# A change to a kernel

A Trainium2 kernel in raw Bass. Each change is traced through the code before it is run; then its result is given, and at the end why.

## The inputs

From the reference program:

~~~python
kernel_name = 'mk_cond_seq_d1_seqx_r4_3995c1'
~~~

The reference program's inputs, by name, type and shape:

~~~text
x: float32 [8, 512, 256]
cond_2048: float32 [8, 512]
mask_BxS_ff1: float32 [8, 512]
L0_cond_norm_w: float32 [256]
L0_cond_norm_b: float32 [256]
L0_cond_q_w: float32 [256, 256]
L0_cond_q_b: float32 [256]
L0_cond_k_w: float32 [256, 256]
L0_cond_k_b: float32 [256]
L0_cond_v_w: float32 [256, 256]
L0_cond_v_b: float32 [256]
L0_cond_emb_w: float32 [512, 512]
L0_cond_emb_b: float32 [512]
L0_cond_sb_norm_w: float32 [256]
L0_cond_sb_norm_b: float32 [256]
L0_cond_out_w: float32 [256, 256]
L0_cond_out_b: float32 [256]
~~~

## The kernel

This version passes the check below. Parts that the changes do not touch are left out, as marked.

~~~python
from contextlib import ExitStack
import concourse.bass as bass
from concourse import mybir
F32 = mybir.dt.float32
BF16 = mybir.dt.bfloat16
ALU = mybir.AluOpType
ACT = mybir.ActivationFunctionType
AXIS_X = mybir.AxisListType.X
P = 128
B, T, D = 8, 512, 256
HEADS = 16
HD = D // HEADS
TE = 512
EPS = 1e-5
MASKED = 1000000.0
CH = T // P
KD = D // P
KE = TE // P
GH = 4
NG = HEADS // GH
GC = GH * HD
STEPS = NG * CH
UNITS = STEPS * GH
MAX_LEAD = 6
P_SLOTS = 4
ST_BANKS = 2
MX_BANKS = 3
JOB_BANKS = 2
PARTS = 3
ROWS_PROD = 6 * HD
ROWS_MASK = ROWS_PROD + PARTS
ROWS_ALL = ROWS_MASK + 2
VW = 32
X_DMAS = 2
WEIGHT_DMAS = 2 * KD + 2 + 2
EMB_DMAS = 6
ROW_DMAS = 7
TWO_ONES = 1.0 + 0x3F80 / 2 ** 23
MID, END = range(2)
JOBS = [
# ... lines 41 to 46 left out
EARLIER = {("proj", 1): 7, ("vproj", 1): 8, ("proj", 2): 9}
TURN_STEP = 4
EMBEDDING_STEP = 11
WARM_FIRST = {4: 4, 7: 6, 9: 2}
WARM_LAST = {0: 24, 8: 10}
X_STAT = [(0, 1), (0, 3), (1, 0), (1, 1), (1, 3)]
Y_STAT = [(3, 2), (3, 3), (4, 2), (4, 3), (5, 1)]
def jobs_at(b, step, place):
    if step < 0:
        b, step = b - 1, step + STEPS
    moved = EARLIER if isinstance(b, int) and b == -1 else {}
    return [(n, b) for n, j in enumerate(JOBS) if (moved.get(j[2:4], j[0]), j[1]) == (step, place)]
def bank_of(unit, banks):
    return unit % banks if unit < UNITS - 1 else 1
def bank_before(unit, banks):
    return next(v for v in range(unit - 1, unit - UNITS, -1) if bank_of(v % UNITS, banks) == bank_of(unit, banks))
def exists(batch):
    return not isinstance(batch, int) or 0 <= batch < B
def job_exists(kind, i, db, b):
    if kind == "cturn" and i == NG:
        return exists(b + 1)
    return exists(b + db)
def wait(engine, semaphore, count):
    if not isinstance(count, int) or count > 0:
        engine.wait_ge(semaphore, count)
def wait_apart(engine, met, semaphore, count):
    if not isinstance(count, int):
        engine.wait_ge(met, 1)
    wait(engine, semaphore, count)
def attention_layer(nc, x, cond, mask, norm_w, norm_b, q_w, q_b, k_w, k_b, v_w, v_b,
                    emb_w, emb_b, sb_w, sb_b, out_w, out_b, out):
    with ExitStack() as ctx:
        def sb(name, shape, dt=F32):
            return ctx.enter_context(nc.sbuf_tensor(name, shape, dt))
        def psum(name, shape, dt=F32):
            return ctx.enter_context(nc.psum_tensor(name, shape, dt))
        def sem(name):
            return ctx.enter_context(nc.semaphore(name))
# ... lines 85 to 97 left out
        exponent = sb("exponent", [P, CH])
# ... lines 99 to 110 left out
        mask_col = sb("mask_col", [P, CH, B])
        mask_now = sb("mask_now", [P, CH])
        warm_in = sb("warm_in", [P, T], BF16)
        x_in = sb("x_in", [P, CH, D])
        spacer = sb("spacer", [P, 1])
        x_stats = sb("x_stats", [P, CH, 6])
        x_mv = sb("x_mv", [P, CH, 2])
# ... lines 118 to 125 left out
        q_rows = sb("q_rows", [P, NG, GH, T], BF16)
        k_rows = sb("k_rows", [P, NG, GH, T], BF16)
        negmax = sb("negmax", [P, 2, GH * CH])
        max_parts = sb("max_parts", [GH * CH, 2, 2, P], BF16)
# ... lines 130 to 147 left out
        st_ps = [psum(f"st_ps{i}", [P, T]) for i in range(ST_BANKS)]
        mx_ps = [psum(f"mx_ps{i}", [P, T]) for i in range(MX_BANKS)]
        pv_ps = psum("pv_ps", [P, T])
        job_ps = [psum(f"job_ps{i}", [P, T]) for i in range(JOB_BANKS)]
        qk_dram = nc.dram_tensor("qk_dram", (NG, PARTS, HD, 2 * GH, T), BF16, kind="Internal").ap()
        mask_dram = nc.dram_tensor("mask_dram", (B, PARTS, T), BF16, kind="Internal").ap()
# ... lines 154 to 160 left out
        parts_saved = [sem(f"parts_saved{i}") for i in range(PARTS)]
        rows_filled = [sem(f"rows_filled{i}") for i in range(NG)]
        max_filled = [sem(f"max_filled{i}") for i in range(NG)]
        out_saved = sem("out_saved")
        warm_ready = sem("warm_ready")
        consts_ready = sem("consts_ready")
        q_preset = sem("q_preset")
        k_preset = sem("k_preset")
        tanh_ready = sem("tanh_ready")
        mask_turned = sem("mask_turned")
        mask_col_ready = sem("mask_col_ready")
# ... lines 172 to 181 left out
        max_ready = sem("max_ready")
        st_ready = sem("st_ready")
        pv_done = sem("pv_done")
        turned = {k: sem(f"{k}_done") for k in ("proj", "yturn", "cturn", "xturn", "hturn", "outp", "vproj")}
        max_done = sem("max_done")
# ... lines 187 to 200 left out
        x_stat_ready = sem("x_stat_ready")
        x_rstd_ready = sem("x_rstd_ready")
# ... lines 203 to 214 left out
        def batch_of(view, batch):
            return view[bass.ds(batch, 1)].rearrange("a p c f -> (a p) c f")
        def emptied(kind, i, batch):
            if kind == "proj":
                return part0_ready, NG * batch + i + 1
            if kind == "yturn":
                return y_ready, NG * batch + i + 1
            if kind == "cturn":
                return max_split, NG * batch + i + 1
            of = {"xturn": xt_ready, "vproj": v_plain_ready, "hturn": h_lin_ready, "outp": out_ready}[kind]
            return of, 2 * batch + i + 1
        def bank_freed(at, b):
            for back in range(at - JOB_BANKS, at - 2 * len(JOBS), -JOB_BANKS):
                _, _, kind, i, db = JOBS[back % len(JOBS)]
                loop_b = b + back // len(JOBS)
                if isinstance(loop_b, int) and loop_b < -1:
                    return None
                if job_exists(kind, i, db, loop_b):
                    return emptied(kind, i, loop_b + db)
            return None
        def run(engine, body, stop=B - 1):
            for b in (-1, 0, 1):
                body(b)
            with engine.Fori(2, stop) as b:
                body(b)
            for b in range(stop, B + 1):
                body(b)
        block = ctx.enter_context(nc.Block())
        @block.tensor
        def _(pe):
            def keep_warm(ps, count):
                for _ in range(count):
                    pe.matmul(ps[:, :], warm_in[:, 0:P], warm_in[:, :], start=True, stop=True)
            pe.wait_ge(warm_ready, 1)
            keep_warm(pv_ps, 8)
            pe.wait_ge(consts_ready, 1)
            pe.wait_ge(mask_loaded, 16)
            for c in range(CH):
# ... lines 253 to 255 left out
            def turn_cond():
                pe.wait_ge(silu_ready, 1)
                for k in range(KE):
                    mm = pe.transpose(st_ps[1][:, k * B:(k + 1) * B], cond_silu[:, k * P:(k + 1) * P], ident[0:B, 0:B])
                mm.then_inc(cond_turned, 1)
            def embedding(m):
                if m == 0:
                    pe.wait_ge(cond_ready, 1)
                    pe.wait_ge(emb_loaded, EMB_DMAS * 16)
                    pe.wait_ge(part0_ready, NG - 1)
                for k in range(KE):
                    mm = pe.matmul(job_ps[0][:, m * B:(m + 1) * B], w_e[:, k, m * P:(m + 1) * P], cond_t[:, k, :],
                                   start=(k == 0), stop=(k == KE - 1))
                mm.then_inc(emb_ready, 1)
            def max_unit(b, t, h):
                ahead = t + MAX_LEAD
                mb, step = (b, ahead) if ahead < STEPS else (b + 1, ahead - STEPS)
                if not exists(mb):
                    return
                g, c = step // CH, step % CH
                if c == 0 and h == 0:
                    pe.wait_ge(rows_filled[g], ROW_DMAS * 16 * (mb + 1))
                u = GH * step + h
                wait(pe, max_done, UNITS * mb + bank_before(u, MX_BANKS) + 1)
                pe.matmul(mx_ps[bank_of(u, MX_BANKS)][:, :], q_rows[0:ROWS_MASK, g, h, c * P:(c + 1) * P],
                          k_rows[0:ROWS_MASK, g, h, :], start=True, stop=True).then_inc(max_ready, 1)
            def st_unit(b, t, h):
                if not exists(b):
                    return
                g, c = t // CH, t % CH
                if c == 0 and h == 0:
                    pe.wait_ge(max_filled[g], 2 * 16 * (b + 1))
                    if isinstance(b, int) and b == 0 and g == 0:
                        pe.wait_ge(mask_col_ready, 1)
                        pe.wait_ge(cond_ready, 1)
                u = GH * t + h
                wait(pe, exp_done, UNITS * b + bank_before(u, ST_BANKS) + 1)
                pe.matmul(st_ps[bank_of(u, ST_BANKS)][:, :], k_rows[0:ROWS_ALL, g, h, c * P:(c + 1) * P],
                          q_rows[0:ROWS_ALL, g, h, :], start=True, stop=True).then_inc(st_ready, 1)
            def pv_step(b, t):
                b, t = (b, t - 1) if t else (b - 1, STEPS - 1)
                if not exists(b):
                    return
                g, c = t // CH, t % CH
                if c == 0:
                    pe.wait_ge(v_ready, NG * b + g + 1)
                    wait(pe, yt_ready, NG * b + g)
                pe.wait_ge(exp_done, UNITS * b + GH * (t + 1))
                for h in range(GH):
                    mm = pe.matmul(pv_ps[VW * h:VW * (h + 1), :], v_rows[:, c, g * GH + h, :], probs[:, t % P_SLOTS, h, :],
                                   start=(c == 0), stop=(c == CH - 1), tile_position=(0, VW * h), skip_group_check=True)
                mm.then_inc(pv_done, 1)
            def job(at, b):
                _, _, kind, i, db = JOBS[at]
                if not job_exists(kind, i, db, b):
                    return
                ps, d = job_ps[at % JOB_BANKS], b + db
                freed = bank_freed(at, b)
                if isinstance(b, int) and b == 0 and at == JOB_BANKS:
                    pe.wait_ge(setup_done, 1)
                if freed:
                    wait(pe, *freed)
                if kind == "proj":
                    if isinstance(d, int) and d == 0 and i == 0:
                        pe.wait_ge(weights_loaded, WEIGHT_DMAS * 16)
                    pe.wait_ge(xt_ready, KD * (d + 1))
                    for k in range(KD):
                        mm = pe.matmul(ps[:, :], w_qk[:, k, i, :], x_norm_t[:, k, :], start=(k == 0), stop=(k == KD - 1))
                elif kind == "vproj":
                    pe.wait_ge(xt_ready, KD * (d + 1))
                    for c in range(2):
                        tok = (2 * i + c) * P
                        for k in range(KD):
                            mm = pe.matmul(ps[:, c * D:(c + 1) * D], x_norm_t[:, k, tok:tok + P], w_v[:, k, :],
                                           start=(k == 0), stop=(k == KD - 1))
                elif kind == "xturn":
                    pe.wait_ge(x_norm_ready, CH * (d + 1))
                    for c in range(CH):
                        mm = pe.transpose(ps[:, c * P:(c + 1) * P], x_norm[:, c, i * P:(i + 1) * P], ident[:, :])
                elif kind == "cturn":
                    pe.wait_ge(max_done, GH * CH * (NG * d + i + 1))
                    mm = pe.transpose(ps[0:GH * CH, 0:P], negmax[:, i % 2, :], ident[:, :])
                elif kind == "yturn":
                    pe.wait_ge(yt_ready, NG * d + i + 1)
                    for c in range(CH):
                        mm = pe.transpose(ps[:, c * P:(c + 1) * P], y_t[:, c * P:(c + 1) * P], ident[:, :])
                elif kind == "hturn":
                    pe.wait_ge(y_norm_ready, CH * (d + 1))
                    for c in range(CH):
                        mm = pe.transpose(ps[:, c * P:(c + 1) * P], y_norm[:, c, i * P:(i + 1) * P], ident[:, :])
                else:
                    pe.wait_ge(h_ready, KD * (d + 1))
                    for c in range(2):
                        tok = (2 * i + c) * P
                        for k in range(KD):
                            mm = pe.matmul(ps[:, c * D:(c + 1) * D], h_t[:, k, tok:tok + P], w_o[:, k, :],
                                           start=(k == 0), stop=(k == KD - 1))
                mm.then_inc(turned[kind], 1)
            def body(b):
                for t in range(STEPS):
                    for h in range(GH):
                        if h == GH // 2:
                            pv_step(b, t)
                            for n, at_b in jobs_at(b, t, MID):
                                job(n, at_b)
                        max_unit(b, t, h)
                        st_unit(b, t, h)
                        if isinstance(b, int) and b == -1 and t + MAX_LEAD >= STEPS:
                            keep_warm(pv_ps, 1)
                    for n, at_b in jobs_at(b, t, END):
                        job(n, at_b)
                    if isinstance(b, int) and b == -1 and t == TURN_STEP:
                        turn_cond()
                    if isinstance(b, int) and b == -1 and 0 <= t - EMBEDDING_STEP < 2 * KD:
                        embedding(t - EMBEDDING_STEP)
                    if isinstance(b, int) and b == -1 and t in WARM_FIRST:
                        keep_warm(pv_ps, WARM_FIRST[t])
                    if isinstance(b, int) and b == B and t in WARM_LAST:
                        keep_warm(mx_ps[0], WARM_LAST[t])
            run(pe, body)
        @block.scalar
        def _(act):
            act.wait_ge(cond_loaded, 16)
            act.activation(cond_tanh[:, :], cond_in[:, :], ACT.Tanh, scale=0.5).then_inc(tanh_ready, 1)
            act.wait_ge(norm_loaded, 2 * 16)
            def exp_unit(b, t, h):
                if not exists(b):
                    return
                u = GH * t + h
                if h == 0:
                    wait(act, pv_done, STEPS * b + t - P_SLOTS + 1)
                act.wait_ge(st_ready, UNITS * b + u + 1)
                act.activation(probs[:, t % P_SLOTS, h, :], st_ps[bank_of(u, ST_BANKS)][:, :], ACT.Exp).then_inc(exp_done, 1)
            def read_job(at, b, half):
                _, _, kind, i, db = JOBS[at]
# ... lines 391 to 393 left out
                if kind == "proj" and half == 1:
                    wait(act, parts_saved[0], 16 * (NG * d + i))
                    act.activation(qk_parts[:, 0, :], ps[:, :], ACT.Identity,
                                   bias=qkb_col[:, i:i + 1]).then_inc(part0_ready, 1)
# ... lines 398 to 402 left out
                elif kind == "proj":
                    act.wait_ge(turned["proj"], NG * d + i + 1)
                    wait(act, rest_ready, NG * d + i)
                    act.activation(qk_full[:, :], ps[:, :], ACT.Identity, bias=qkb_col[:, i:i + 1])
                elif kind == "xturn":
                    act.wait_ge(turned["xturn"], KD * d + i + 1)
                    wait(act, turned["proj"], NG * d)
                    act.activation(x_norm_t[:, i, :], ps[:, :], ACT.Identity, bias=nb_col[:, i:i + 1],
                                   scale=nw_col[:, i:i + 1]).then_inc(xt_ready, 1)
                elif kind == "vproj":
                    act.wait_ge(turned["vproj"], 2 * d + i + 1)
                    wait(act, v_biased_ready, NG * d)
                    act.copy(v_plain[:, 2 * i:2 * i + 2, :], ps[:, :].rearrange("p (c f) -> p c f", f=D)
                             ).then_inc(v_plain_ready, 1)
                elif kind == "hturn":
                    act.wait_ge(turned["hturn"], KD * d + i + 1)
                    act.wait_ge(mod_ready, d + 1)
                    wait(act, h_ready, KD * d)
                    act.activation(h_tanh[:, i, :], ps[:, :], ACT.Tanh, bias=mod_now[:, 1, i:i + 1],
                                   scale=mod_now[:, 0, i:i + 1])
                elif kind == "cturn":
                    g = i % NG
                    act.wait_ge(max_split, NG * d + i + 1)
                    for part in range(2):
                        act.dma_start(
                            q_rows[ROWS_MASK + part:ROWS_MASK + part + 1, g, :, :].rearrange(
                                "p h (c t) -> p (h c) t", t=P),
                            max_parts[:, i % 2, part:part + 1, :]).then_inc(max_filled[g], 16)
            def yt_copy(b, t):
                n = t // CH - 1
                b, g = (b, n) if n >= 0 else (b - 1, NG - 1)
                if not exists(b):
                    return
                act.wait_ge(pv_done, STEPS * b + CH * (g + 1))
                wait(act, turned["yturn"], NG * b + g)
                act.copy(y_t[:, :], pv_ps[:, :]).then_inc(yt_ready, 1)
            def body(b):
                for t in range(STEPS):
                    exp_unit(b, t, 0)
                    exp_unit(b, t, 1)
                    for n, at_b in jobs_at(b, t - 1, END):
                        read_job(n, at_b, 1)
                    if t % CH == 0:
                        yt_copy(b, t)
                    for n, at_b in jobs_at(b, t, MID):
                        if JOBS[n][2] != "cturn":
                            read_job(n, at_b, 0)
                    exp_unit(b, t, 2)
                    exp_unit(b, t, 3)
                    for n, at_b in jobs_at(b, t, MID):
                        read_job(n, at_b, 0 if JOBS[n][2] == "cturn" else 1)
                    for n, at_b in jobs_at(b, t, END):
                        read_job(n, at_b, 0)
            run(act, body)
        @block.vector
        def _(dve):
            dve.memset(warm_in[:, :].bitcast(F32), 0.0).then_inc(warm_ready, 1)
            dve.memset(k_rows[ROWS_PROD:P, 0:NG // 2, :, :].bitcast(F32), TWO_ONES)
            def mask_rows():
                dve.wait_ge(mask_loaded, 16)
                dve.tensor_scalar(mask_bias[:, :], mask_in[:, :], -1.0, MASKED, ALU.add, ALU.mult).then_inc(setup_chain, 1)
                dve.wait_ge(setup_chain, 2)
                dve.tensor_copy(mask_parts[:, 0, :], mask_bias[:, :]).then_inc(setup_chain, 1)
                dve.wait_ge(setup_chain, 3)
                dve.tensor_tensor(mask_rest[:, 0, :], mask_bias[:, :], mask_parts[:, 0, :], ALU.subtract).then_inc(setup_chain, 1)
                dve.wait_ge(setup_chain, 4)
                dve.tensor_copy(mask_parts[:, 1, :], mask_rest[:, 0, :]).then_inc(setup_chain, 1)
                dve.wait_ge(setup_chain, 5)
                dve.tensor_tensor(mask_rest[:, 1, :], mask_rest[:, 0, :], mask_parts[:, 1, :], ALU.subtract).then_inc(setup_chain, 1)
                dve.wait_ge(setup_chain, 6)
                dve.tensor_copy(mask_parts[:, 2, :], mask_rest[:, 1, :]).then_inc(maskp_ready, 1)
                dve.memset(k_rows[ROWS_PROD:P, NG // 2:NG, :, :].bitcast(F32), TWO_ONES).then_inc(k_preset, 1)
            def silu_of_cond():
                dve.wait_ge(tanh_ready, 1)
                dve.scalar_tensor_tensor(cond_tanh[:, :], cond_tanh[:, :], 1.0, cond_in[:, :], ALU.add, ALU.mult
                                         ).then_inc(setup_chain, 1)
                dve.wait_ge(setup_chain, 1)
                dve.tensor_scalar(cond_silu[:, :], cond_tanh[:, :], 0.5, None, ALU.mult).then_inc(silu_ready, 1)
                dve.wait_ge(mask_turned, 1)
                dve.tensor_copy(mask_col[:, :, :], st_ps[0][:, 0:CH * B].rearrange("p (c b) -> p c b", b=B)
                                ).then_inc(mask_col_ready, 1)
            def embedding():
                dve.wait_ge(emb_ready, 2 * KD)
                for m in range(2 * KD):
                    dve.tensor_scalar(emb_t[:, m, :], job_ps[0][:, m * B:(m + 1) * B], eb_col[:, m:m + 1],
                                      1.0 if m < KD else 0.0, ALU.add, ALU.add).then_inc(setup_chain, 1)
                dve.wait_ge(setup_chain, 6 + 2 * KD)
                for k in range(KD):
                    dve.tensor_scalar(mod_full[:, 0, k, :], emb_t[:, k, :], sbw_col[:, k:k + 1], None, ALU.mult)
                    dve.scalar_tensor_tensor(mod_full[:, 1, k, :], emb_t[:, k, :], sbb_col[:, k:k + 1], emb_t[:, KD + k, :],
                                             ALU.mult, ALU.add).then_inc(setup_chain, 1)
                dve.wait_ge(setup_chain, 6 + 3 * KD)
                dve.tensor_scalar(mod_half[:, :, :, :], mod_full[:, :, :, :], 0.5, None, ALU.mult).then_inc(setup_done, 1)
            def max_unit(b, t, h):
                ahead = t + MAX_LEAD
                mb, step = (b, ahead) if ahead < STEPS else (b + 1, ahead - STEPS)
                if not exists(mb):
                    return
                g, c = step // CH, step % CH
                if c == 0 and h == 0:
                    wait(dve, turned["cturn"], NG * mb + g - 1)
                dve.wait_ge(max_ready, UNITS * mb + GH * step + h + 1)
                dve.tensor_reduce(negmax[:, g % 2, h * CH + c:h * CH + c + 1], mx_ps[bank_of(GH * step + h, MX_BANKS)][:, :],
                                  AXIS_X, ALU.max, negate=True).then_inc(max_done, 1)
            def stats(src, raw, c):
                dve.bn_stats(raw[:, c, :], src[:, c, :]).then_inc(bn_ready, 1)
            def moments(raw, mv, negmean, vareps, ready, nth):
                dve.wait_ge(bn_ready, 2 * CH * nth + CH)
                dve.memset(spacer[:, :], 0.0)
                for c in range(CH):
                    dve.bn_aggr(mv[:, c, :], raw[:, c, :]).then_inc(bn_ready, 1)
                dve.wait_ge(bn_ready, 2 * CH * (nth + 1))
                dve.tensor_scalar(negmean[:, :], mv[:, :, 0], -1.0, None, ALU.mult)
                dve.tensor_scalar(vareps[:, :], mv[:, :, 1], EPS, None, ALU.add).then_inc(ready, 1)
            def half_norm(src, dst, negmean, rstd, rstd_ready, norm_ready, d):
                dve.wait_ge(rstd_ready, d + 1)
                for c in range(CH // 2, CH):
                    dve.tensor_scalar(dst[:, c, :], src[:, c, :], negmean[:, c:c + 1], rstd[:, c:c + 1],
                                      ALU.add, ALU.mult).then_inc(norm_ready, 1)
            def split_max(at, b):
# ... lines 523 to 526 left out
                dve.wait_ge(turned["cturn"], n + 1)
                if not isinstance(b, int) or n >= 2:
                    lap, slot = (b, i - 2) if i >= 2 else (b - 1, i - 2 + NG)
                    dve.wait_ge(max_filled[slot], 2 * 16 * (lap + 1))
                dve.tensor_copy(max_parts[:, i % 2, 0, :], ps[0:GH * CH, 0:P]).then_inc(split_chain, 1)
                dve.wait_ge(split_chain, n + 1)
                dve.tensor_tensor(max_parts[:, i % 2, 1, :], ps[0:GH * CH, 0:P], max_parts[:, i % 2, 0, :],
                                  ALU.subtract).then_inc(max_split, 1)
            def read_job(at, b):
                _, _, kind, i, db = JOBS[at]
                if not job_exists(kind, i, db, b):
                    return
                ps, d = job_ps[at % JOB_BANKS], b + db
                if kind == "yturn":
                    by_head = ps[:, :].rearrange("p (c h w) -> p c h w", h=GH, w=VW)
                    dve.wait_ge(turned["yturn"], NG * d + i + 1)
                    wait(dve, y_ready, NG * d + i)
                    dve.reciprocal(y_recip[:, :, :], by_head[:, :, :, HD]).then_inc(recip_ready, 1)
                    dve.wait_ge(recip_ready, NG * d + i + 1)
                    wait(dve, y_norm_ready, CH * d)
                    dve.tensor_tensor(y[:, :, i * GC:(i + 1) * GC].rearrange("p c (h l) -> p c h l", l=HD),
                                      by_head[:, :, :, 0:HD],
                                      y_recip[:, :, :].unsqueeze(3).broadcast_to((P, CH, GH, HD)),
                                      ALU.mult).then_inc(y_ready, 1)
                elif kind == "outp":
                    dve.wait_ge(turned["outp"], 2 * d + i + 1)
                    dve.wait_ge(res_ready, d + 1)
                    wait(dve, out_saved, 2 * 16 * d)
                    dve.tensor_tensor(out_sb[:, 2 * i:2 * i + 2, :], ps[:, :].rearrange("p (c f) -> p c f", f=D),
                                      x_res[:, 2 * i:2 * i + 2, :], ALU.add).then_inc(out_ready, 1)
            def late_job(at, b):
                _, _, kind, i, db = JOBS[at]
                if not job_exists(kind, i, db, b):
# ... lines 560 to 597 left out
            def body(b):
                for t in range(STEPS):
                    for h in range(GH):
                        max_unit(b, t, h)
                        if h == 0:
                            for n, at_b in jobs_at(b, t - 1, END):
                                read_job(n, at_b)
                        if h == 1:
                            for n, at_b in jobs_at(b, t, MID):
                                if JOBS[n][2] == "cturn":
                                    split_max(n, at_b)
                            for n, at_b in jobs_at(b, t - 2, END):
                                late_job(n, at_b)
                        x_stat(b, t, h)
                        y_stat(b, t, h)
                    if t == 1 and isinstance(b, int) and b == -1:
                        silu_of_cond()
                        mask_rows()
                    if t == TURN_STEP and isinstance(b, int) and b == -1:
                        dve.wait_ge(cond_turned, 1)
                        dve.tensor_copy(cond_t[:, :, :], st_ps[1][:, 0:KE * B].rearrange("p (k b) -> p k b", b=B)).then_inc(cond_ready, 1)
                    if t == 0 and isinstance(b, int) and b == 0:
                        embedding()
            def nth_stats(b, which):
                if not isinstance(b, int):
                    return 2 * b + which
                return sum(exists(i + 1) + exists(i - 1) for i in range(-1, b)) + (which if exists(b + 1) else 0)
            run(dve, body)
        @block.gpsimd
        def _(pool):
            pool.memset(ident[:, :], 1.0).then_inc(pool_chain, 1)
            pool.memset(exponent[:, :], -0.5)
            pool.wait_ge(pool_chain, 1)
            pool.affine_select(ident[:, :], ident[:, :], pattern=[[-1, P]], compare_op=ALU.is_equal, fill=0.0,
                               base=0, channel_multiplier=1).then_inc(consts_ready, 1)
            pool.wait_ge(consts_ready, 1)
            pool.memset(q_rows[ROWS_PROD:P, :, :, :].bitcast(F32), TWO_ONES).then_inc(q_preset, 1)
            pool.wait_ge(q_preset, 1)
            def presets():
                pool.memset(v_rows[:, :, :, :], 0.0).then_inc(pool_chain, 1)
                pool.wait_ge(pool_chain, 2)
                pool.memset(v_rows[:, :, :, HD:HD + 1], 1.0).then_inc(pool_chain, 1)
                pool.wait_ge(pool_chain, 3)
            def norm(src, dst, negmean, vareps, rstd, stat_ready, rstd_ready, norm_ready, d, chunks):
                pool.wait_ge(stat_ready, d + 1)
                pool.tensor_tensor(rstd[:, :], vareps[:, :], exponent[:, :], ALU.pow).then_inc(rstd_ready, 1)
                wait_apart(pool, consts_ready, rstd_ready, d + 1)
                for c in range(chunks):
                    pool.tensor_scalar(dst[:, c, :], src[:, c, :], negmean[:, c:c + 1], rstd[:, c:c + 1],
                                       ALU.add, ALU.mult).then_inc(norm_ready, 1)
            def take_rest(b, i, db):
                if not exists(b + db):
                    return
                n = NG * (b + db) + i
                pool.wait_ge(part0_ready, n + 1)
                wait(pool, part1_ready, n)
                wait(pool, part2_ready, n)
                pool.tensor_tensor(qk_rest[:, :], qk_full[:, :], qk_parts[:, 0, :], ALU.subtract).then_inc(rest_ready, 1)
            def take_part2(b, i, db):
                if not exists(b + db):
                    return
                n = NG * (b + db) + i
                pool.wait_ge(part1_ready, n + 1)
                wait(pool, parts_saved[2], 16 * n)
                pool.tensor_tensor(qk_parts[:, 2, :], qk_rest[:, :], qk_parts[:, 1, :], ALU.subtract).then_inc(part2_ready, 1)
            def values(b, g):
# ... lines 664 to 677 left out
            def body(b):
                if exists(b + 1):
                    wait(pool, turned["xturn"], KD * (b + 1))
                    norm(x_in, x_norm, x_negmean, x_vareps, x_rstd, x_stat_ready, x_rstd_ready, x_norm_ready, b + 1,
                         CH // 2 if isinstance(b, int) and b == -1 else CH)
                if isinstance(b, int) and b == -1:
                    presets()
                take_rest(b, 3, 0)
                take_part2(b, 3, 0)
                if exists(b - 1):
                    wait(pool, turned["hturn"], KD * (b - 1))
                    norm(y, y_norm, y_negmean, y_vareps, y_rstd, y_stat_ready, y_rstd_ready, y_norm_ready, b - 1,
                         CH // 2 if isinstance(b, int) and b == B else CH)
                    wait(pool, h_lin_ready, KD * (b - 1))
                    if isinstance(b, int) and b == 1:
                        pool.wait_ge(setup_done, 1)
                    pool.tensor_copy(mod_now[:, :, :], mod_half[:, :, :, bass.ds(b - 1, 1)].rearrange("p a k b -> p a (k b)")
                                     ).then_inc(mod_ready, 1)
                values(b, 3)
                if exists(b + 1):
                    if isinstance(b, int) and b == -1:
                        pool.wait_ge(mask_col_ready, 1)
                    wait_apart(pool, consts_ready, v_ready, NG * (b + 1))
                    pool.tensor_copy(mask_now[:, :], mask_col[:, :, bass.ds(b + 1, 1)].rearrange("p c b -> p (c b)")
                                     ).then_inc(now_ready, 1)
                take_rest(b, 0, 1)
                take_part2(b, 0, 1)
                if exists(b - 1):
                    pool.wait_ge(res_loaded, 16 * b)
                    pool.tensor_tensor(x_res[:, :, :], x_res[:, :, :],
                                       ob_row[:, :].unsqueeze(1).broadcast_to((P, CH, D)), ALU.add).then_inc(res_ready, 1)
                take_rest(b, 1, 1)
                take_part2(b, 1, 1)
                if exists(b + 1):
                    pool.wait_ge(now_ready, b + 2)
                values(b + 1, 0)
                take_rest(b, 2, 1)
                take_part2(b, 2, 1)
                values(b + 1, 1)
                values(b + 1, 2)
            run(pool, body)
        @block.sync
        def _(sp):
            for c in range(X_DMAS):
                sp.dma_start(x_in[:, 2 * c:2 * c + 2, :], batch_of(x_dram, 0)[:, 2 * c:2 * c + 2, :]).then_inc(x_loaded, 16)
            with nc.allow_non_contiguous_dma(reason="small vectors, once"):
                for dst, src in ((nb_col, norm_b), (nw_col, norm_w)):
                    sp.dma_start(dst[:, :], src.rearrange("(k p) -> p k", p=P)).then_inc(norm_loaded, 16)
                sp.dma_start(cond_in[:, :], cond[:, :]).then_inc(cond_loaded, 16)
                sp.dma_start(mask_in[:, :], mask[:, :]).then_inc(mask_loaded, 16)
                loads = [(w_qk[:, k, :, n * GC:(n + 1) * GC], w[k * P:(k + 1) * P, :].rearrange("p (g c) -> p g c", c=GC))
                         for k in range(KD) for n, w in enumerate((q_w, k_w))]
# ... lines 730 to 734 left out
                for dst, src in loads:
                    sp.dma_start(dst, src).then_inc(weights_loaded, 16)
                loads = [(sbw_col[:, :], sb_w.rearrange("(k p) -> p k", p=P)),
                         (sbb_col[:, :], sb_b.rearrange("(k p) -> p k", p=P)),
# ... lines 739 to 743 left out
                for dst, src in loads:
                    sp.dma_start(dst, src).then_inc(emb_loaded, 16)
            sp.wait_ge(maskp_ready, 1)
            sp.dma_start(mask_dram[:, :, :], mask_parts[:, :, :]).then_inc(mask_saved, 16)
            sp.wait_ge(mask_saved, 16)
            sp.wait_ge(q_preset, 1)
            sp.wait_ge(k_preset, 1)
            def spread(b, i, db):
                d = b + db
                if not exists(d):
                    return
                n = NG * d + i
                q_src, k_src = (qk_dram[i, :, :, m * GH:(m + 1) * GH, :].rearrange("s l h t -> s l (h t)") for m in range(2))
                def save(part, ready):
                    sp.wait_ge(ready, n + 1)
                    sp.dma_start(qk_dram[i, part].rearrange("l h t -> h l t"), qk_parts[:, part, :]
                                 ).then_inc(parts_saved[part], 16)
                def fill(part):
                    sp.wait_ge(parts_saved[part], 16 * (n + 1))
                    first, count = (0, 3, 5)[part], PARTS - part
                    sp.dma_start(k_rows[first * HD:(first + count) * HD, i, :, :].rearrange("p h t -> p (h t)"),
                                 k_src[part:part + 1].broadcast_to((count, HD, GH * T))).then_inc(rows_filled[i], 16)
                    first, count = (5, 3, 0)[part], part + 1
                    sp.dma_start(q_rows[first * HD:(first + count) * HD, i, :, :].rearrange("p h t -> p (h t)"),
                                 q_src[0:count]).then_inc(rows_filled[i], 16)
                save(0, part0_ready)
                sp.dma_start(k_rows[ROWS_PROD:ROWS_MASK, i, :, :],
                             mask_dram[bass.ds(d, 1)].rearrange("a s t -> (a s) t").unsqueeze(1).broadcast_to(
                                 (PARTS, GH, T))).then_inc(rows_filled[i], 16)
                save(1, part1_ready)
                save(2, part2_ready)
                fill(0)
                fill(1)
                fill(2)
            def body(b):
                if exists(b - 1):
                    wait_apart(sp, maskp_ready, out_ready, 2 * (b - 1))
                    sp.dma_start(x_res[:, :, :], batch_of(x_dram, b - 1)).then_inc(res_loaded, 16)
                spread(b, 3, 0)
                spread(b, 0, 1)
                if exists(b + 2):
                    wait_apart(sp, maskp_ready, x_norm_ready, CH * (b + 2))
                    for c in range(X_DMAS):
                        sp.dma_start(x_in[:, 2 * c:2 * c + 2, :], batch_of(x_dram, b + 2)[:, 2 * c:2 * c + 2, :]
                                     ).then_inc(x_loaded, 16)
                spread(b, 1, 1)
                for i in range(2):
                    if exists(b - 1):
                        wait_apart(sp, maskp_ready, out_ready, 2 * (b - 1) + i + 1)
                        sp.dma_start(batch_of(out_dram, b - 1)[:, 2 * i:2 * i + 2, :], out_sb[:, 2 * i:2 * i + 2, :]
                                     ).then_inc(out_saved, 16)
                    if i == 0:
                        spread(b, 2, 1)
            run(sp, body, B - 2)
            sp.wait_ge(out_saved, 2 * 16 * B)
_INS = ["x", "cond_2048", "mask_BxS_ff1", "L0_cond_norm_w", "L0_cond_norm_b", "L0_cond_q_w", "L0_cond_q_b",
        "L0_cond_k_w", "L0_cond_k_b", "L0_cond_v_w", "L0_cond_v_b", "L0_cond_emb_w", "L0_cond_emb_b",
        "L0_cond_sb_norm_w", "L0_cond_sb_norm_b", "L0_cond_out_w", "L0_cond_out_b"]
def kernel(**inputs):
# ... lines 803 to 808 left out
    for name in _INS:
        a = _np.ascontiguousarray(inputs[name])
        arrays[f"in_{name}"] = a
        args.append(nc.dram_tensor(f"in_{name}", a.shape, _mybir.dt.from_np(a.dtype), kind="ExternalInput").ap())
    args.append(nc.dram_tensor("out_0", (B, T, D), F32, kind="ExternalOutput").ap())
# ... lines 814 to 817 left out
~~~

## The check

Each version is built for the chip and then run in the instruction-level simulator with its race detector on. The run must end, and the outputs must be finite and agree with the reference within bounds. A version can fail by a data race, a semaphore race, a deadlock, NaN or inf, wrong values, a read of memory that it has not written, or a refusal by the build. The simulator fills memory that was never written with NaN and refuses most reads of bytes that still belong to an earlier tile.

## Change 1, to the kernel above

~~~diff
--- before.py
+++ after.py
@@ -27,14 +27,22 @@
 MX_BANKS = 3
 JOB_BANKS = 2
 PARTS = 3
-ROWS_PROD = 6 * HD
-ROWS_MASK = ROWS_PROD + PARTS
-ROWS_ALL = ROWS_MASK + 2
+HALF = 64
+MAIN = 3 * HD
+MASK_AT = MAIN
+MAX_AT = MASK_AT + PARTS
+MAIN_ALL = MAX_AT + 2
+MAIN_BASE = (0, HALF)
+REST_BASE = (MAIN_ALL, HALF - MAIN)
+ROWS_ALL = (MAIN_ALL + MAIN, HALF + MAIN_ALL)
+ORDER = (0, 2, 1, 3)
 VW = 32
 X_DMAS = 2
 WEIGHT_DMAS = 2 * KD + 2 + 2
 EMB_DMAS = 6
-ROW_DMAS = 7
+ROW_DMAS = 14
+MAX_DMAS = 4
+PRESET_DMAS = 6
 TWO_ONES = 1.0 + 0x3F80 / 2 ** 23
 MID, END = range(2)
 JOBS = [
@@ -111,6 +119,8 @@
         mask_col = sb("mask_col", [P, CH, B])
         mask_now = sb("mask_now", [P, CH])
         warm_in = sb("warm_in", [P, T], BF16)
+        ones_in = sb("ones_in", [HD, 2 * T], BF16)
+        zeros_in = sb("zeros_in", [HD, 2 * T], BF16)
         x_in = sb("x_in", [P, CH, D])
         spacer = sb("spacer", [P, 1])
         x_stats = sb("x_stats", [P, CH, 6])
@@ -164,8 +174,8 @@
         out_saved = sem("out_saved")
         warm_ready = sem("warm_ready")
         consts_ready = sem("consts_ready")
-        q_preset = sem("q_preset")
-        k_preset = sem("k_preset")
+        ones_ready = sem("ones_ready")
+        rows_preset = sem("rows_preset")
         tanh_ready = sem("tanh_ready")
         mask_turned = sem("mask_turned")
         mask_col_ready = sem("mask_col_ready")
@@ -267,31 +277,37 @@
                     mm = pe.matmul(job_ps[0][:, m * B:(m + 1) * B], w_e[:, k, m * P:(m + 1) * P], cond_t[:, k, :],
                                    start=(k == 0), stop=(k == KE - 1))
                 mm.then_inc(emb_ready, 1)
-            def max_unit(b, t, h):
+            def max_pair(b, t, j):
                 ahead = t + MAX_LEAD
                 mb, step = (b, ahead) if ahead < STEPS else (b + 1, ahead - STEPS)
                 if not exists(mb):
                     return
                 g, c = step // CH, step % CH
-                if c == 0 and h == 0:
+                if c == 0 and j == 0:
                     pe.wait_ge(rows_filled[g], ROW_DMAS * 16 * (mb + 1))
-                u = GH * step + h
-                wait(pe, max_done, UNITS * mb + bank_before(u, MX_BANKS) + 1)
-                pe.matmul(mx_ps[bank_of(u, MX_BANKS)][:, :], q_rows[0:ROWS_MASK, g, h, c * P:(c + 1) * P],
-                          k_rows[0:ROWS_MASK, g, h, :], start=True, stop=True).then_inc(max_ready, 1)
-            def st_unit(b, t, h):
+                u = GH * step + j
+                freed = max(bank_before(u, MX_BANKS), bank_before(u + 1, MX_BANKS))
+                wait(pe, max_done, UNITS * mb + freed + 1)
+                for half in range(2):
+                    h, base = ORDER[j + half], MAIN_BASE[half]
+                    pe.matmul(mx_ps[bank_of(u + half, MX_BANKS)][:, :],
+                              q_rows[base:base + MAX_AT, g, h, c * P:(c + 1) * P],
+                              k_rows[base:base + MAX_AT, g, h, :], start=True, stop=True,
+                              tile_position=(base, 0)).then_inc(max_ready, 1)
+            def st_unit(b, t, j):
                 if not exists(b):
                     return
                 g, c = t // CH, t % CH
-                if c == 0 and h == 0:
-                    pe.wait_ge(max_filled[g], 2 * 16 * (b + 1))
+                if c == 0 and j == 0:
+                    pe.wait_ge(max_filled[g], MAX_DMAS * 16 * (b + 1))
                     if isinstance(b, int) and b == 0 and g == 0:
                         pe.wait_ge(mask_col_ready, 1)
                         pe.wait_ge(cond_ready, 1)
-                u = GH * t + h
+                u, h = GH * t + j, ORDER[j]
+                rows = ROWS_ALL[h // 2]
                 wait(pe, exp_done, UNITS * b + bank_before(u, ST_BANKS) + 1)
-                pe.matmul(st_ps[bank_of(u, ST_BANKS)][:, :], k_rows[0:ROWS_ALL, g, h, c * P:(c + 1) * P],
-                          q_rows[0:ROWS_ALL, g, h, :], start=True, stop=True).then_inc(st_ready, 1)
+                pe.matmul(st_ps[bank_of(u, ST_BANKS)][:, :], k_rows[0:rows, g, h, c * P:(c + 1) * P],
+                          q_rows[0:rows, g, h, :], start=True, stop=True).then_inc(st_ready, 1)
             def pv_step(b, t):
                 b, t = (b, t - 1) if t else (b - 1, STEPS - 1)
                 if not exists(b):
@@ -353,13 +369,14 @@
                 mm.then_inc(turned[kind], 1)
             def body(b):
                 for t in range(STEPS):
-                    for h in range(GH):
-                        if h == GH // 2:
+                    for j in range(GH):
+                        if j == GH // 2:
                             pv_step(b, t)
                             for n, at_b in jobs_at(b, t, MID):
                                 job(n, at_b)
-                        max_unit(b, t, h)
-                        st_unit(b, t, h)
+                        if j % 2 == 0:
+                            max_pair(b, t, j)
+                        st_unit(b, t, j)
                         if isinstance(b, int) and b == -1 and t + MAX_LEAD >= STEPS:
                             keep_warm(pv_ps, 1)
                     for n, at_b in jobs_at(b, t, END):
@@ -375,14 +392,23 @@
             run(pe, body)
         @block.scalar
         def _(act):
+            act.wait_ge(ones_ready, 2)
+            for side, at, count in ((q_rows, MASK_AT, PARTS), (k_rows, MAX_AT, 2)):
+                for half in range(2):
+                    act.dma_start(side[MAIN_BASE[half] + at:MAIN_BASE[half] + at + count, :, 2 * half:2 * half + 2, :]
+                                  .rearrange("p g h t -> p g (h t)"),
+                                  ones_in[0:count, :].unsqueeze(1).broadcast_to((count, NG, 2 * T))).then_inc(rows_preset, 16)
+            for side in (q_rows, k_rows):
+                act.dma_start(side[0:HD, :, 2:4, :].rearrange("p g h t -> p g (h t)"),
+                              zeros_in[:, :].unsqueeze(1).broadcast_to((HD, NG, 2 * T))).then_inc(rows_preset, 16)
             act.wait_ge(cond_loaded, 16)
             act.activation(cond_tanh[:, :], cond_in[:, :], ACT.Tanh, scale=0.5).then_inc(tanh_ready, 1)
             act.wait_ge(norm_loaded, 2 * 16)
-            def exp_unit(b, t, h):
+            def exp_unit(b, t, j):
                 if not exists(b):
                     return
-                u = GH * t + h
-                if h == 0:
+                u, h = GH * t + j, ORDER[j]
+                if j == 0:
                     wait(act, pv_done, STEPS * b + t - P_SLOTS + 1)
                 act.wait_ge(st_ready, UNITS * b + u + 1)
                 act.activation(probs[:, t % P_SLOTS, h, :], st_ps[bank_of(u, ST_BANKS)][:, :], ACT.Exp).then_inc(exp_done, 1)
@@ -424,10 +450,13 @@
                     g = i % NG
                     act.wait_ge(max_split, NG * d + i + 1)
                     for part in range(2):
-                        act.dma_start(
-                            q_rows[ROWS_MASK + part:ROWS_MASK + part + 1, g, :, :].rearrange(
-                                "p h (c t) -> p (h c) t", t=P),
-                            max_parts[:, i % 2, part:part + 1, :]).then_inc(max_filled[g], 16)
+                        for half in range(2):
+                            row = MAIN_BASE[half] + MAX_AT + part
+                            act.dma_start(
+                                q_rows[row:row + 1, g, 2 * half:2 * half + 2, :].rearrange(
+                                    "p h (c t) -> p (h c) t", t=P),
+                                max_parts[2 * CH * half:2 * CH * (half + 1), i % 2, part:part + 1, :]
+                            ).then_inc(max_filled[g], 16)
             def yt_copy(b, t):
                 n = t // CH - 1
                 b, g = (b, n) if n >= 0 else (b - 1, NG - 1)
@@ -457,7 +486,8 @@
         @block.vector
         def _(dve):
             dve.memset(warm_in[:, :].bitcast(F32), 0.0).then_inc(warm_ready, 1)
-            dve.memset(k_rows[ROWS_PROD:P, 0:NG // 2, :, :].bitcast(F32), TWO_ONES)
+            dve.memset(ones_in[:, :].bitcast(F32), TWO_ONES).then_inc(ones_ready, 1)
+            dve.memset(zeros_in[:, :].bitcast(F32), 0.0).then_inc(ones_ready, 1)
             def mask_rows():
                 dve.wait_ge(mask_loaded, 16)
                 dve.tensor_scalar(mask_bias[:, :], mask_in[:, :], -1.0, MASKED, ALU.add, ALU.mult).then_inc(setup_chain, 1)
@@ -471,7 +501,6 @@
                 dve.tensor_tensor(mask_rest[:, 1, :], mask_rest[:, 0, :], mask_parts[:, 1, :], ALU.subtract).then_inc(setup_chain, 1)
                 dve.wait_ge(setup_chain, 6)
                 dve.tensor_copy(mask_parts[:, 2, :], mask_rest[:, 1, :]).then_inc(maskp_ready, 1)
-                dve.memset(k_rows[ROWS_PROD:P, NG // 2:NG, :, :].bitcast(F32), TWO_ONES).then_inc(k_preset, 1)
             def silu_of_cond():
                 dve.wait_ge(tanh_ready, 1)
                 dve.scalar_tensor_tensor(cond_tanh[:, :], cond_tanh[:, :], 1.0, cond_in[:, :], ALU.add, ALU.mult
@@ -493,16 +522,16 @@
                                              ALU.mult, ALU.add).then_inc(setup_chain, 1)
                 dve.wait_ge(setup_chain, 6 + 3 * KD)
                 dve.tensor_scalar(mod_half[:, :, :, :], mod_full[:, :, :, :], 0.5, None, ALU.mult).then_inc(setup_done, 1)
-            def max_unit(b, t, h):
+            def max_unit(b, t, j):
                 ahead = t + MAX_LEAD
                 mb, step = (b, ahead) if ahead < STEPS else (b + 1, ahead - STEPS)
                 if not exists(mb):
                     return
-                g, c = step // CH, step % CH
-                if c == 0 and h == 0:
+                g, c, h = step // CH, step % CH, ORDER[j]
+                if c == 0 and j == 0:
                     wait(dve, turned["cturn"], NG * mb + g - 1)
-                dve.wait_ge(max_ready, UNITS * mb + GH * step + h + 1)
-                dve.tensor_reduce(negmax[:, g % 2, h * CH + c:h * CH + c + 1], mx_ps[bank_of(GH * step + h, MX_BANKS)][:, :],
+                dve.wait_ge(max_ready, UNITS * mb + GH * step + j + 1)
+                dve.tensor_reduce(negmax[:, g % 2, h * CH + c:h * CH + c + 1], mx_ps[bank_of(GH * step + j, MX_BANKS)][:, :],
                                   AXIS_X, ALU.max, negate=True).then_inc(max_done, 1)
             def stats(src, raw, c):
                 dve.bn_stats(raw[:, c, :], src[:, c, :]).then_inc(bn_ready, 1)
@@ -527,7 +556,7 @@
                 dve.wait_ge(turned["cturn"], n + 1)
                 if not isinstance(b, int) or n >= 2:
                     lap, slot = (b, i - 2) if i >= 2 else (b - 1, i - 2 + NG)
-                    dve.wait_ge(max_filled[slot], 2 * 16 * (lap + 1))
+                    dve.wait_ge(max_filled[slot], MAX_DMAS * 16 * (lap + 1))
                 dve.tensor_copy(max_parts[:, i % 2, 0, :], ps[0:GH * CH, 0:P]).then_inc(split_chain, 1)
                 dve.wait_ge(split_chain, n + 1)
                 dve.tensor_tensor(max_parts[:, i % 2, 1, :], ps[0:GH * CH, 0:P], max_parts[:, i % 2, 0, :],
@@ -630,9 +659,6 @@
             pool.wait_ge(pool_chain, 1)
             pool.affine_select(ident[:, :], ident[:, :], pattern=[[-1, P]], compare_op=ALU.is_equal, fill=0.0,
                                base=0, channel_multiplier=1).then_inc(consts_ready, 1)
-            pool.wait_ge(consts_ready, 1)
-            pool.memset(q_rows[ROWS_PROD:P, :, :, :].bitcast(F32), TWO_ONES).then_inc(q_preset, 1)
-            pool.wait_ge(q_preset, 1)
             def presets():
                 pool.memset(v_rows[:, :, :, :], 0.0).then_inc(pool_chain, 1)
                 pool.wait_ge(pool_chain, 2)
@@ -746,8 +772,7 @@
             sp.wait_ge(maskp_ready, 1)
             sp.dma_start(mask_dram[:, :, :], mask_parts[:, :, :]).then_inc(mask_saved, 16)
             sp.wait_ge(mask_saved, 16)
-            sp.wait_ge(q_preset, 1)
-            sp.wait_ge(k_preset, 1)
+            sp.wait_ge(rows_preset, PRESET_DMAS * 16)
             def spread(b, i, db):
                 d = b + db
                 if not exists(d):
@@ -758,23 +783,35 @@
                     sp.wait_ge(ready, n + 1)
                     sp.dma_start(qk_dram[i, part].rearrange("l h t -> h l t"), qk_parts[:, part, :]
                                  ).then_inc(parts_saved[part], 16)
-                def fill(part):
-                    sp.wait_ge(parts_saved[part], 16 * (n + 1))
-                    first, count = (0, 3, 5)[part], PARTS - part
-                    sp.dma_start(k_rows[first * HD:(first + count) * HD, i, :, :].rearrange("p h t -> p (h t)"),
-                                 k_src[part:part + 1].broadcast_to((count, HD, GH * T))).then_inc(rows_filled[i], 16)
-                    first, count = (5, 3, 0)[part], part + 1
-                    sp.dma_start(q_rows[first * HD:(first + count) * HD, i, :, :].rearrange("p h t -> p (h t)"),
-                                 q_src[0:count]).then_inc(rows_filled[i], 16)
+                def fill(side, half, first, count, source):
+                    sp.dma_start(side[first:first + count, i, 2 * half:2 * half + 2, :].rearrange("p h t -> p (h t)"),
+                                 source).then_inc(rows_filled[i], 16)
+                def of(side_at, half):
+                    at = side_at * GH + 2 * half
+                    return qk_dram[i, :, :, at:at + 2, :].rearrange("s l h t -> l s (h t)")
                 save(0, part0_ready)
-                sp.dma_start(k_rows[ROWS_PROD:ROWS_MASK, i, :, :],
-                             mask_dram[bass.ds(d, 1)].rearrange("a s t -> (a s) t").unsqueeze(1).broadcast_to(
-                                 (PARTS, GH, T))).then_inc(rows_filled[i], 16)
+                for half in range(2):
+                    row = MAIN_BASE[half] + MASK_AT
+                    sp.dma_start(k_rows[row:row + PARTS, i, 2 * half:2 * half + 2, :],
+                                 mask_dram[bass.ds(d, 1)].rearrange("a s t -> (a s) t").unsqueeze(1).broadcast_to(
+                                     (PARTS, 2, T))).then_inc(rows_filled[i], 16)
                 save(1, part1_ready)
                 save(2, part2_ready)
-                fill(0)
-                fill(1)
-                fill(2)
+                sp.wait_ge(parts_saved[0], 16 * (n + 1))
+                for half in range(2):
+                    main = MAIN_BASE[half]
+                    fill(q_rows, half, main, 2 * HD, of(0, half)[:, 0:1].broadcast_to((HD, 2, 2 * T)))
+                    fill(k_rows, half, main + 2 * HD, HD, of(1, half)[:, 0])
+                sp.wait_ge(parts_saved[1], 16 * (n + 1))
+                for half in range(2):
+                    main = MAIN_BASE[half]
+                    fill(k_rows, half, main, 2 * HD, of(1, half)[:, 0:2])
+                    fill(q_rows, half, main + 2 * HD, HD, of(0, half)[:, 1])
+                sp.wait_ge(parts_saved[2], 16 * (n + 1))
+                for half in range(2):
+                    rest = REST_BASE[half]
+                    fill(k_rows, half, rest, MAIN, of(1, half)[:, 0:PARTS])
+                    fill(q_rows, half, rest, MAIN, of(0, half)[:, ::-1])
             def body(b):
                 if exists(b - 1):
                     wait_apart(sp, maskp_ready, out_ready, 2 * (b - 1))
~~~

### Trace

1. Hunks in order.
- Constants: `MAIN`=48, `MASK_AT`=48, `MAX_AT`=51, `MAIN_ALL`=53, `MAIN_BASE`=(0,64), `REST_BASE`=(53,16), `ROWS_ALL`=(101,117), `ORDER`=(0,2,1,3), `ROW_DMAS`=14, `MAX_DMAS`=4, `PRESET_DMAS`=6.
- `ones_in`, `zeros_in`: SBUF, 2 KiB per partition each.
- `q_preset`, `k_preset` replaced by `ones_ready`, `rows_preset`.
- PE: `max_pair` issues two 51-row matmuls with `tile_position=(base, 0)`; `st_unit` reads 101 or 117 rows; body calls pairs at j=0,2.
- ACT: six preset DMAs; `exp_unit` reordered; four max-row DMAs per group.
- DVE: memsets of `ones_in`, `zeros_in`; `k_rows` memsets removed; `max_unit` reordered; `split_max` count changed.
- Pool: `wait_ge(consts_ready, 1)`, the `q_rows` memset and `wait_ge(q_preset, 1)` removed.
- SP: waits `rows_preset`; `spread` fills per half.

2. Row layout. Heads 0,1: main 0..47, mask 48..50, max 51..52, rest 53..100, so 101 rows. Heads 2,3: zeros 0..15, rest 16..63, main 64..111, mask 112..114, max 115..116, so 117 rows. There is no hole and no overlap. Every row below `ROWS_ALL` has a writer.

3. Do the products still match? `of` gives `l s (h t)`, so 32 rows run as 2l+s. Main: q holds q0 twice while k holds k0,k1; the next 16 rows hold q1 and k0. Rest: k holds k0,k1,k2, and q under `[:, ::-1]` holds q2,q1,q0. The sum is k0q0+k1q0+k0q1+k0q2+k1q1+k2q0, the old six terms. The max uses three terms only, but it is a shift that the ones column of `v_rows` normalises away. The reversed slice is on a DRAM source; whether the builder takes it is not stated by the Trainium skill.

4. Presets. `TWO_ONES` has bits 0x3F803F80, a pair of bf16 ones. Q mask rows and K max rows get ones; rows 0..15 of heads 2,3 get zeros. The DMA shapes are [3,4,1024], [2,4,1024] and [16,4,1024] on both sides. Four plus two gives 6, and SP waits for 96, the full total. ACT waits `ones_ready` at 2, the DVE memset of `zeros_in`. PE reads come after `rows_filled`, whose DMAs SP issues after that 96. Ordered.

5. Counts. `spread` issues 2 mask fills plus 4+4+4, which is 14. `cturn` issues 2 parts times 2 halves, which is 4, matching both `MAX_DMAS` waits. Max parts: `negmax` column h*4+c becomes partition h*4+c; half 0 sends 0..7, half 1 sends 8..15, [8,1,128] into [1,8,128]. Both sides hold 1024 elements in the same order.

6. Can the two row tiles meet in one bank? Pair (0,1) uses banks 0,1; (2,3) uses 2,0; a middle pair (30,31) uses 0,1; the last pair (62,63) uses 2,1. `freed` is -1, then 0, then 28 for unit 30, and 61 for unit 62. Each wait covers the later of both previous users, since DVE reduces in unit order. The Trainium skill's page on PSUM warns about different row tiles in one bank; here the banks always differ. K=51 at bases 0 and 64 fits 64-row tiles, and operand starts agree with `tile_position`. Two `then_inc(max_ready, 1)` come from matmuls which, by the skill's TensorE page, complete in program order.

7. Could the earlier second matmul of a pair lock PE? At j=0 it needs unit u-2 reduced, which is j=2 of the previous step. DVE reaches that after `split_max` for that step's MID job, which PE issues before its own j=2 pair. At j=2 it needs this step's j=0 unit, reduced before `read_job`. The printed waits form no cycle; `late_job`, `x_stat` and `y_stat` are partly left out.

8. Refills against older reads. The mask fill still follows `save(0, part0_ready)`, and `part0_ready` comes from ACT after its exps of the earlier steps. The proj placement in `JOBS` is left out, but refills start at the same point as before. The max DMAs write rows 51,52 and 115,116, while `max_pair` reads only up to `base+MAX_AT`. No new conflict appears.

9. Pool block. What did the removed waits cover? The surviving order is:
`pool.memset(ident[:, :], 1.0).then_inc(pool_chain, 1)`
`pool.memset(exponent[:, :], -0.5)`
`pool.wait_ge(pool_chain, 1)`
`pool.affine_select(...).then_inc(consts_ready, 1)`
`exponent` has no increment of its own. `pool_chain` at 1 is met by the memset in front of it, so it says nothing about `exponent`. Formerly `wait_ge(consts_ready, 1)` and `wait_ge(q_preset, 1)` followed, each met by an instruction after the `exponent` memset. Both are gone.

10. Who reads `exponent` first? In the body at b=-1, `wait(pool, turned["xturn"], 0)` emits nothing. `norm` then does `pool.wait_ge(stat_ready, 1)` and `tensor_tensor(rstd, vareps, exponent, ALU.pow)`. `wait_apart` comes after that read and, with int b, does not emit the `consts_ready` wait anyway. `presets()` with its `pool_chain` waits also comes after it.

11. Is there an order through another engine? `x_stat_ready` comes from DVE `moments`. The `X_STAT` places end at (1,3), before `silu_of_cond()` at the end of t=1; only there does DVE wait `mask_turned`, which hangs on PE's `consts_ready` wait. `max_unit` at b=-1 is absent before t=10. The body of `x_stat` is left out, but `moments` as printed waits only `bn_ready`, and its inputs are x loads. No printed chain leads from the `exponent` memset to `x_stat_ready`.

12. Does same-engine Pool order close it? The Trainium skill's GPSIMD page says that consecutive Pool instructions are no barrier between cores; for [P, CH] elementwise work each core reads its own partitions, so the chip hazard is slight. The kernel nevertheless waits on other such pairs in Pool, among them: `ident` memset to `affine_select`, `v_rows` memset to memset, `rstd` write to read. A detector that orders accesses by semaphores has nothing for `exponent`. A detector excusing same-queue order would let it through.

13. Other waits lost. `ident` is read by PE, behind its own `consts_ready` wait. `k_preset` protected only `k_rows`, now under `rows_preset`. `presets()` needs `pool_chain` 2, then 3, unchanged.

14. Weighing. Layout, counts, banks and DMA ordering hold. The one gap is the write of `exponent` and its first read by the `pow`, left without a semaphore once the two Pool waits went. It is met early, on every schedule, if the detector demands a wait within Pool. Smaller doubts are the `::-1` slice and the 4 KiB of SBUF, whose total cannot be formed. The forecast is a data race on `exponent`.

Verdict before the run: it fails with a data race (chance of passing: 36 in 100).

### Result

The version failed with a data race.

~~~text
RaceCondition: Single-core race (core 0)
READ(exponent) without proper synchronization with prior op WRITE(exponent) which is Pool instruction #6, but this READ is only synchronized with Pool instructions through #5.
Prior Instruction I-4336 :  PL Memset out=[dt.float32@exponent_set:[[4, 128], [1, 4]]] mode=Const constant=3204448256 
Current Instruction I-4340 :  PL TensorTensor wait:S[x_stat_ready]>=1 out=[dt.float32@x_rstd_set:[[4, 128], [1, 4]]] in=[dt.float32@x_vareps_set:[[4, 128], [1, 4]], dt.float32@exponent_set:[[4, 128], [1, 4]]] op=AluOpType.pow  update:S[x_rstd_ready]++1
~~~

## Trying a fix

Steps 9 and 10 found this: Pool instruction #6 (I-4336) sets `exponent`, and the `pow` (I-4340) is covered only through #5, the `ident` memset. The removed `pool.wait_ge(consts_ready, 1)` is the fault; restoring it alone covers #6, with no count changed.

~~~diff
--- before.py
+++ after.py
@@ -660,4 +660,5 @@
             pool.affine_select(ident[:, :], ident[:, :], pattern=[[-1, P]], compare_op=ALU.is_equal, fill=0.0,
                                base=0, channel_multiplier=1).then_inc(consts_ready, 1)
+            pool.wait_ge(consts_ready, 1)
             def presets():
                 pool.memset(v_rows[:, :, :, :], 0.0).then_inc(pool_chain, 1)
~~~

The wait is met by `affine_select`, which follows the `exponent` memset in Pool, so the `pow` is covered past #6. The accepted kernel held the same wait. No count or space changes, and no cycle arises, since `affine_select` needs only Pool's own `pool_chain`. What remains is a second fault that the early stop hid, in the row fills, the reversed slice at run time or the paired matmuls; the trace found none there. Chance of passing: 85 in 100.

The patched version passed the check.

The pass confirms that the restored wait closes the race on `exponent` and that no second fault shows; the patched version was not run on a chip. For the checker the patch is a cure. It holds Pool until `affine_select` is done, though the `pow` does not read `ident`. Placing the `exponent` memset ahead of the `ident` memset is another place to mend; no run tested it.

## Why change 1 failed

The rule behind the message is that a Pool read needs a wait that reaches its Pool producer, or an explicit drain between the two; queue order does not count. Before the change, either of the two removed waits reached past the `exponent` memset, because the instruction that met it was issued later in Pool.

On a chip the pair looks harmless. Both accesses are fp32 [128, 4] operands from partition 0, so each core reads the 16 partitions it wrote itself; the GPSIMD page's hazard is a read of partitions that a different core wrote. The DVE statistics also lie between them. This was not run on a chip.

The trace in hindsight. The forecast was right, and by the true cause. Step 9 decided it: "`pool_chain` at 1 is met by the memset in front of it". Steps 10 and 11 then found the first reader and no printed path through another engine.

Step 7 is false for two pairs, as step 6's own numbers show. At the first pair of a batch, `freed` is -1, unit 63 of the batch before, which is j=3 of the previous step and not j=2. At the last pair it is 61, this step's j=1 unit and not j=0. Neither changes the forecast.

Steps 7, 8 and 11 leaned on left-out lines (`late_job`, `x_stat`, `y_stat`, `JOBS`). Step 12 left open whether the checker excuses same-queue order; the result says it does not. The patched version's pass settles, for the build and simulator, the `::-1` source, the SBUF growth, the row tiles and the fills.

To carry over. When a block is removed together with its waits, list every earlier instruction on that engine whose output is read later, whether or not it has an increment of its own. Check that each reader still comes, directly or through another engine, after a wait on an increment of that instruction or, if it is a compute instruction and not a DMA, after a wait on an increment of a later compute instruction of the same engine or after an explicit drain of that engine.
